# A change to a kernel

A Trainium2 kernel in Tile for eight cores. Each change is traced through the code before it is run; then its result is given, and at the end why.

## The inputs

From the reference program:

~~~python
kernel_name = 'mk_recurrent_d1_jaxref_r4_507147'
~~~

The reference program's inputs, by name, type and shape, before any split over the cores:

~~~text
L0_attn_x: bfloat16 [8, 1024, 256]
L0_attn_input_weights: bfloat16 [256, 256]
L0_attn_xis: bfloat16 [256]
L0_attn_proj_matrix: bfloat16 [256, 256]
L0_ffn_w1_w: bfloat16 [1024, 256]
L0_ffn_w1_s: bfloat16 [1024]
L0_ffn_w2_w: bfloat16 [1024, 256]
L0_ffn_w2_s: bfloat16 [1024]
L0_ffn_h1_w: bfloat16 [1024, 1024]
L0_ffn_h1_s: bfloat16 [1024]
L0_ffn_h2_w: bfloat16 [1024, 1024]
L0_ffn_h2_s: bfloat16 [1024]
L0_ffn_w3_w: bfloat16 [256, 1024]
L0_ffn_w3_s: bfloat16 [256]
~~~

## The kernel

This version passes the check below.

~~~python
import math
import concourse.bass as bass
from concourse import mybir
from concourse.libnrt import logical_to_physical_core_id
from concourse.masks import make_identity
from concourse.replica_groups import get_dma_mask_from_physical
BF = mybir.dt.bfloat16
F32 = mybir.dt.float32
ACT = mybir.ActivationFunctionType
ALU = mybir.AluOpType
ET = mybir.EngineType
CORES = ("core_a", "core_b", "hbm")
CHUNKS = [[0, 1], [2, 3], [4], [5], [6], [7]]
XI = [[0, 1, 2, 3], [4, 6, 5, 7]]
A11, A12, NA22, S1, S2, S3, S4 = range(7)
def input_shard_spec():
    return {
        "L0_attn_x": (CORES, None, None),
        "L0_ffn_h1_w": (("core_a", "core_b"), "hbm"),
        "L0_ffn_h2_w": (("core_a", "core_b"), "hbm"),
        "L0_ffn_h2_s": (("core_a", "core_b"),),
        "L0_ffn_w3_w": (None, CORES),
        "L0_attn_input_weights": (CORES, None),
    }
def kernel(tc, ins, outs):
    nc = tc.nc
    x, out = ins["L0_attn_x"], outs[0]
    w1, w2 = ins["L0_ffn_w1_w"], ins["L0_ffn_w2_w"]
    h1w, h2w, w3 = ins["L0_ffn_h1_w"], ins["L0_ffn_h2_w"], ins["L0_ffn_w3_w"]
    xis = ins["L0_attn_xis"]
    V, G, S, PE = nc.vector, nc.gpsimd, nc.scalar, nc.tensor
    with (
        tc.sbuf_pool(name="const", bufs=1) as cp,
        tc.sbuf_pool(name="work", bufs=2) as wp,
        tc.psum_pool(name="ps", bufs=8) as pp,
    ):
        def ps_f32():
            return pp.tile([128, 512], F32, name="ps", tag="ps")
        def ps_bf():
            return pp.tile([128, 1024], BF, name="psb", tag="ps")
        def flat(ap):
            return ap.rearrange("p a b -> p (a b)")
        ident = cp.tile([128, 128], BF, name="ident")
        x_sb = cp.tile([128, 8, 256], BF, name="x_sb")
        w12_sb = cp.tile([128, 16, 256], BF, name="w12_sb", tag="hB0")
        w1_sb, w2_sb = w12_sb[:, 0:8, :], w12_sb[:, 8:16, :]
        pj_sb = cp.tile([128, 2, 256], BF, name="pj_sb")
        iw_sb = cp.tile([32, 256], BF, name="iw_sb")
        h1_sb = cp.tile([128, 2, 512], BF, name="h1_sb")
        h2_sb = cp.tile([128, 2, 512], BF, name="h2_sb")
        w3_sb = cp.tile([128, 2, 128], BF, name="w3_sb")
        sca_sb = cp.tile([16, 128], BF, name="sca_sb")
        scb_sb = cp.tile([14, 128], BF, name="scb_sb")
        xis_bc = cp.tile([128, 256], BF, name="xis_bc")
        xv = x[0].rearrange("(p i) d -> p i d", i=8)
        w1v = w1.rearrange("(t p) d -> p t d", p=128)
        w2v = w2.rearrange("(t p) d -> p t d", p=128)
        nc.sync.dma_start(out=x_sb[:, 0:2, :], in_=xv[:, 0:2, :])
        S.dma_start(out=x_sb[:, 2:4, :], in_=xv[:, 2:4, :])
        nc.sync.dma_start(out=w1_sb[:, 0:4, :], in_=w1v[:, 0:4, :])
        nc.sync.dma_start(out=x_sb[:, 4:8, :], in_=xv[:, 4:8, :])
        S.dma_start(out=w2_sb[:, 0:4, :], in_=w2v[:, 0:4, :])
        nc.sync.dma_start(out=sca_sb[0:8, :], in_=ins["L0_ffn_w1_s"].rearrange("(t p) -> t p", p=128))
        nc.sync.dma_start(out=sca_sb[8:16, :], in_=ins["L0_ffn_w2_s"].rearrange("(t p) -> t p", p=128))
        nc.sync.dma_start(out=w1_sb[:, 4:8, :], in_=w1v[:, 4:8, :])
        nc.sync.dma_start(out=w2_sb[:, 4:8, :], in_=w2v[:, 4:8, :])
        nc.sync.dma_start(out=h1_sb[:], in_=h1w.rearrange("(h q) k -> q h k", h=2))
        nc.sync.dma_start(out=pj_sb[:], in_=ins["L0_attn_proj_matrix"].rearrange("(t p) d -> p t d", p=128))
        nc.sync.dma_start(out=h2_sb[:], in_=h2w.rearrange("(h q) k -> q h k", h=2))
        pid = nc.sync.partition_id()
        pid_act = S.partition_id()
        zero = cp.tile([128, 512], BF, name="zero")
        V.memset(zero[:], 0.0)
        make_identity(nc, ident[:])
        dummy = cp.tile([128, 1], F32, name="dummy")
        eps = cp.tile([128, 1], F32, name="eps")
        V.memset(eps[:], 1e-5)
        S.activation(dummy[:], zero[:, 0:1], ACT.Sqrt)
        w12T = cp.tile([128, 4, 1024], BF, name="w12T", tag="hB1")
        w1T, w2T = w12T[:, 0:2, :], w12T[:, 2:4, :]
        pjT = cp.tile([128, 2, 256], BF, name="pjT")
        iwT = cp.tile([128, 2, 32], BF, name="iwT")
        mine = [cp.tile([128, 1792 + 320 * l], BF, name=f"mine{l}") for l in range(2)]
        ev = [cp.tile([128, 8, 1792 + 320 * l], BF, name=f"ev{l}") for l in range(2)]
        recv = [cp.tile([128, 7, 256 * len(c)], BF, name=f"recv{n}") for n, c in enumerate(CHUNKS)]
        sca = cp.tile([128, 16], F32, name="sca")
        scb = cp.tile([128, 14], F32, name="scb")
        bias2 = cp.tile([128, 2], F32, name="bias2")
        nhab = cp.tile([128, 256], BF, name="nhab")
        xn = cp.tile([128, 8, 256], BF, name="xn", tag="xn")
        y_sb = [cp.tile([128, 256 * len(c)], BF, name=f"y{n}") for n, c in enumerate(CHUNKS)]
        xnT = [cp.tile([128, 2, 512], BF, name=f"xnT{g}") for g in range(2)]
        xsq = [cp.tile([128, 512], BF, name=f"xsq{g}") for g in range(2)]
        feat = [cp.tile([128, 2, 512], BF, name=f"feat{g}") for g in range(2)]
        s_sb = [cp.tile([128, 4, 256], BF, name=f"s{g}") for g in range(2)]
        hA = [cp.tile([128, 8, 512], BF, name=f"hA{g}", tag=f"hA{g}") for g in range(2)]
        def tr(ps_ap, in_ap):
            n = in_ap.shape[0]
            PE.transpose(ps_ap, in_ap, ident[:n, :n])
        mvs, rss = [], []
        sts = {}
        def ln_bn(t):
            sts[t] = wp.tile([128, 6], F32, name=f"st{t}", bufs=1)
            V.bn_stats(sts[t][:], x_sb[:, t, :])
        def ln_rstd(g):
            mv = cp.tile([128, 4, 2], F32, name=f"mv{g}")
            for i in range(4):
                V.bn_aggr(mv[:, i, :], sts[4 * g + i][:])
            rs = cp.tile([128, 4], F32, name=f"rs{g}")
            S.activation(rs[:], mv[:, :, 1], ACT.Sqrt, bias=eps[:])
            mvs.append(mv)
            rss.append(rs)
        def ln_recip(g):
            V.reciprocal(rss[g][:], rss[g][:])
        def ln_norm(g, i, eng):
            mv, rs = mvs[g], rss[g]
            o, xi = xn[:, 4 * g + i, :], x_sb[:, 4 * g + i, :]
            eng.tensor_scalar(o, xi, mv[:, i, 0:1], rs[:, i : i + 1], ALU.subtract, ALU.mult)
        def xn_transpose(g, eng):
            ps = ps_bf()
            for i in range(4):
                for kt in range(2):
                    tr(ps[:, kt * 512 + i * 128 : kt * 512 + (i + 1) * 128],
                       xn[:, XI[g][i], kt * 128 : (kt + 1) * 128])
            if eng is S:
                S.copy(flat(xnT[g][:]), ps[:])
            else:
                V.tensor_copy(flat(xnT[g][:]), ps[:])
        def w_transpose(src, dst, half, eng):
            ps = ps_bf()
            for kt in range(2):
                for i in range(4):
                    tr(ps[:, kt * 512 + i * 128 : kt * 512 + (i + 1) * 128],
                       src[:, 4 * half + i, kt * 128 : (kt + 1) * 128])
            o = dst[:, :, half * 512 : (half + 1) * 512]
            iv = ps[:].rearrange("p (a b) -> p a b", a=2)
            if eng is S:
                S.copy(o, iv)
            else:
                V.tensor_copy(o, iv)
        raws = {}
        def h_transpose(l, src):
            ps = ps_bf()
            for k in range(4):
                for h in range(2):
                    o = (2 * k + h) * 128
                    tr(ps[:, o : o + 128], src[:, h, k * 128 : (k + 1) * 128])
            raws[l] = cp.tile([128, 1024], BF, name=f"raw{l}", tag="raw")
            V.tensor_copy(raws[l][:], ps[:])
        def h_pieces(l, eng):
            m = mine[l][:, 0:1792].rearrange("p (a b) -> p a b", a=7)
            def blkv(b):
                return m[:, b, :].rearrange("p (k c) -> p k c", k=2)
            rv = raws[l][:].rearrange("p (j c h r) -> p h c j r", j=2, c=2, h=2)
            a11, a12, a21, a22 = rv[:, 0, 0], rv[:, 0, 1], rv[:, 1, 0], rv[:, 1, 1]
            eng.tensor_copy(blkv(A11), a11)
            eng.tensor_copy(blkv(A12), a12)
            eng.tensor_tensor(blkv(S1), a21, a22, ALU.add)
            eng.tensor_tensor(blkv(S3), a11, a21, ALU.subtract)
            eng.tensor_tensor(blkv(S2), blkv(S1), a11, ALU.subtract)
            eng.tensor_scalar(blkv(NA22), a22, -1.0, None, ALU.mult)
            eng.tensor_tensor(blkv(S4), a12, blkv(S2), ALU.subtract)
        def stage1_mm(g, i):
            pa, pb = ps_f32(), ps_f32()
            for kt in range(2):
                PE.matmul(pa[:], w1T[:, kt, i * 128 : (i + 1) * 128], xnT[g][:, kt, :],
                          start=kt == 0, stop=kt == 1)
            for kt in range(2):
                PE.matmul(pb[:], w2T[:, kt, i * 128 : (i + 1) * 128], xnT[g][:, kt, :],
                          start=kt == 0, stop=kt == 1)
            return pa, pb
        def stage1_post(g, i, pab):
            pa, pb = pab
            sil = wp.tile([128, 512], F32, name="sil", bufs=2)
            S.activation(sil[:], pa[:], ACT.Silu, scale=sca[:, i : i + 1])
            V.scalar_tensor_tensor(hA[g][:, i, :], pb[:], sca[:, 8 + i : 9 + i], sil[:], ALU.mult, ALU.mult)
        def stage1_tile(g, i):
            stage1_post(g, i, stage1_mm(g, i))
        Ts = {}
        def t_tiles(key):
            Ts[key] = [wp.tile([128, 4, 256], BF, name=f"T{n}") for n in range(4)]
        def t_ops(key, src, k0):
            t1, t2, t3, t4 = (t[:, k0 : k0 + 2, :] for t in Ts[key])
            sv = src[:].rearrange("p (k h) n -> p h k n", h=2)[:, :, k0 : k0 + 2, :]
            b11, b12, b21, b22 = sv[:, 0, :, 0:256], sv[:, 0, :, 256:512], sv[:, 1, :, 0:256], sv[:, 1, :, 256:512]
            V.tensor_tensor(t1, b12, b11, ALU.subtract)
            V.tensor_tensor(t2, b22, t1, ALU.subtract)
            V.tensor_tensor(t3, b22, b12, ALU.subtract)
            V.tensor_tensor(t4, t2, b21, ALU.subtract)
        def unit(l, g, src, dst, key, ts, c0, w):
            n = len(ts)
            T1, T2, T3, T4 = (t[:, :, c0 : c0 + w] for t in Ts[key])
            sv = src[:].rearrange("p (k h) n -> p h k n", h=2)
            B11, B21 = sv[:, 0, :, c0 : c0 + w], sv[:, 1, :, c0 : c0 + w]
            B22 = sv[:, 1, :, 256 + c0 : 256 + c0 + w]
            P, Q, R, W = ps_f32(), ps_f32(), ps_f32(), ps_f32()
            e = ev[l][:, :, 0:1792].rearrange("p r (b k c) -> p r b k c", b=7, k=2)
            def mm(bank, blk, rhs, first):
                for ti, t in enumerate(ts):
                    for kt in range(4):
                        PE.matmul(bank[:, ti * w : (ti + 1) * w], e[:, 2 * t + kt // 2, blk, kt % 2, :],
                                  rhs[:, kt, :], start=first and ti == 0 and kt == 0, stop=True,
                                  skip_group_check=True)
            def act(half, c, ap, tis=None):
                if l:
                    a, b = (0, n) if tis is None else (tis[0], tis[-1] + 1)
                    o = dst[:].rearrange("p (k h) n -> p h k n", h=2)[:, half, ts[a] : ts[b - 1] + 1, c + c0 : c + c0 + w]
                    S.activation(o, ap[:, a * w : b * w].rearrange("p (k n) -> p k n", k=b - a), ACT.Gelu)
                    return
                for ti, t in enumerate(ts):
                    if tis is None or ti in tis:
                        j = 2 * t + half
                        S.activation(dst[:, j, c + c0 : c + c0 + w], ap[:, ti * w : (ti + 1) * w], ACT.Gelu,
                                     scale=scb[:, j : j + 1])
            m1 = wp.tile([128, 512], F32, name="m1", bufs=1)
            u2 = wp.tile([128, 512], F32, name="u2")
            u3 = wp.tile([128, 512], F32, name="u3", bufs=1)
            c22 = wp.tile([128, 512], F32, name="c22", bufs=1)
            mm(P, A11, B11, True)
            V.tensor_copy(m1[:], P[:])
            mm(Q, S2, T2, True)
            V.tensor_tensor(u2[:], Q[:], m1[:], ALU.add)
            mm(P, A12, B21, False)
            act(0, 0, P)
            yield
            mm(Q, S3, T3, False)
            V.tensor_tensor(u3[:], Q[:], m1[:], ALU.add)
            yield
            mm(R, S1, T1, True)
            V.tensor_tensor(c22[:], R[:], u3[:], ALU.add)
            act(1, 256, c22)
            yield
            mm(W, NA22, T4, True)
            V.tensor_tensor(u3[:], W[:], u3[:], ALU.add)
            act(1, 0, u3)
            yield
            mm(R, S4, B22, False)
            for hh in range(2):
                V.tensor_tensor(u2[:, hh * 256 : (hh + 1) * 256], R[:, hh * 256 : (hh + 1) * 256],
                                u2[:, hh * 256 : (hh + 1) * 256], ALU.add)
                act(0, 256, u2, range(hh * n // 2, (hh + 1) * n // 2))
        def run(*a, mid=()):
            for n, _ in enumerate(unit(*a)):
                if n < len(mid):
                    mid[n]()
        def feats_mm(g):
            sq1 = wp.tile([128, 512], BF, name="sq1")
            G.tensor_tensor(xsq[g][:], xnT[g][:, 0, :], xnT[g][:, 0, :], ALU.mult)
            G.tensor_tensor(sq1[:], xnT[g][:, 1, :], xnT[g][:, 1, :], ALU.mult)
            G.tensor_tensor(xsq[g][:], xsq[g][:], sq1[:], ALU.add)
        def feats(g):
            for r in range(2):
                ps = ps_f32()
                for kt in range(2):
                    PE.matmul(ps[:], pjT[:, kt, r * 128 : (r + 1) * 128], xnT[g][:, kt, :],
                              start=kt == 0, stop=False)
                PE.matmul(ps[:], nhab[:, r * 128 : (r + 1) * 128], xsq[g][:], start=False, stop=True)
                S.activation(feat[g][:, r, :], ps[:], ACT.Exp, scale=scb[:, 10 + r : 11 + r])
        def attn(g):
            for t2 in range(2):
                ps = ps_f32()
                for t in range(2):
                    for r in range(2):
                        PE.matmul(ps[:, t * 256 : (t + 1) * 256],
                                  feat[g][:, r, (2 * t2 + t) * 128 : (2 * t2 + t + 1) * 128],
                                  ev[1][:, :, 2048 + 32 * r : 2080 + 32 * r], start=r == 0, stop=r == 1)
                V.tensor_copy(flat(s_sb[g][:, 2 * t2 : 2 * t2 + 2, :]), ps[:])
        EVEN, ODD = (0, 2, 4, 6), (1, 3, 5, 7)
        def last_mm(t, hsrc, ks, ps=None, d0=0, d1=256):
            first = ps is None
            if first:
                ps = ps_f32()
            for n, kt in enumerate(ks):
                PE.matmul(ps[:, d0:d1], hsrc[:, kt, t * 128 : (t + 1) * 128],
                          ev[1][:, kt, 1792 + d0 : 1792 + d1],
                          start=first and n == 0, stop=not first and n == len(ks) - 1, skip_group_check=True)
            return ps
        def last_a(g, t, ps, d0=0, d1=256):
            n = d1 - d0
            th = wp.tile([128, n], F32, name=f"th{n}")
            qq = wp.tile([128, n], F32, name=f"qq{n}")
            S.activation(th[:], ps[:, d0:d1], ACT.Tanh, scale=0.5)
            V.tensor_tensor(qq[:], ps[:, d0:d1], s_sb[g][:, t, d0:d1], ALU.mult)
            return th, qq, d0, d1
        def last_b(g, t, tq):
            th, qq, d0, d1 = tq
            sg = wp.tile([128, d1 - d0], BF, name=f"sg{d1 - d0}")
            V.scalar_tensor_tensor(sg[:], th[:], 1.0, qq[:], ALU.add, ALU.mult)
            return sg, d0, d1
        def last_c(g, t, sgd):
            sg, d0, d1 = sgd
            tt = XI[g][t]
            n = next(n for n, c in enumerate(CHUNKS) if tt in c)
            o = CHUNKS[n].index(tt) * 256
            V.tensor_tensor(y_sb[n][:, o + d0 : o + d1], sg[:], x_sb[:, tt, d0:d1], ALU.add)
        def last2_a(g, tiles, hsrc):
            pss = [last_mm(t, hsrc, ODD, last_mm(t, hsrc, EVEN)) for t in tiles]
            return [last_a(g, t, ps) for t, ps in zip(tiles, pss)]
        def last2_b(g, tiles, tqs):
            sgs = [last_b(g, t, tq) for t, tq in zip(tiles, tqs)]
            for t, sg in zip(tiles, sgs):
                last_c(g, t, sg)
        with tc.collective(
            replica_groups=[list(range(8))],
            shared_outs=[e[:] for e in ev] + [r[:] for r in recv],
            sems=2 + len(CHUNKS),
        ) as cc:
            def gather(l):
                cc.remote_dma_broadcast_einops(
                    ev[l][:], mine[l][:], remote_sem=cc.sems[l],
                    repeat="R p f -> S p R f",
                )
            def gather_wait(l):
                cc.wait_inc(cc.sems[l], 16, acquire=[ev[l][:]])
            def send(cs):
                for arm in tc.SwitchCoreId([ET.Pool]):
                    r = arm.logical % 8
                    dst = logical_to_physical_core_id(arm.logical - r, arm.node_id_4)
                    inc = 0
                    for q in range(1, 8):
                        src = logical_to_physical_core_id(arm.logical - r + q, arm.node_id_4)
                        inc += get_dma_mask_from_physical(src, dst).bit_count()
                    for c in cs:
                        if r:
                            cc.remote_dma(
                                recv[c][:, r - 1, :], y_sb[c][:], remote_sem=cc.sems[2 + c],
                                pid=dst % 8, routing_id=arm.pa.rid,
                                dma_engine_mask=get_dma_mask_from_physical(int(arm) % 128, dst),
                            )
                        else:
                            cc.wait_inc(cc.sems[2 + c], inc, acquire=[recv[c][:]])
            def store(c):
                n = len(CHUNKS[c])
                t0 = CHUNKS[c][0]
                ov = out.rearrange("r (p i) d -> p r i d", i=8)[:, :, t0 : t0 + n, :]
                S.dma_start(out=ov[:, 0], in_=y_sb[c][:].rearrange("p (i d) -> p i d", i=n), cond=pid_act == 0)
                nc.sync.dma_start(out=ov[:, 1:8],
                                  in_=recv[c][:].rearrange("p r (i d) -> p r i d", i=n),
                                  cond=pid == 0)
            with tc.manual_schedule(engines={ET.PE, ET.Activation, ET.DVE, ET.Pool}):
                ps = ps_f32()
                for i in range(7):
                    PE.matmul(ps[:], zero[:, 0:128], zero[:], start=True, stop=True)
                for t in range(4):
                    ln_bn(t)
                ln_rstd(0)
                ln_recip(0)
                G.dma_start(out=scb_sb[0:8, :], in_=ins["L0_ffn_h1_s"].rearrange("(t p) -> t p", p=128))
                G.dma_start(out=scb_sb[8:10, :], in_=ins["L0_ffn_h2_s"].rearrange("(t p) -> t p", p=128))
                G.dma_start(out=scb_sb[10:12, :], in_=xis.rearrange("(t p) -> t p", p=128))
                G.dma_start(out=scb_sb[12:14, :], in_=ins["L0_ffn_w3_s"].rearrange("(t p) -> t p", p=128))
                G.dma_start(out=iw_sb[:], in_=ins["L0_attn_input_weights"][:, :])
                G.dma_start(out=w3_sb[:], in_=w3.rearrange("(t p) k -> p t k", p=128))
                G.dma_start(out=xis_bc[:], in_=xis.rearrange("(o d) -> o d", o=1).to_broadcast([128, 256]))
                for i in range(4):
                    ln_norm(0, i, V)
                w_transpose(w1_sb, w1T, 0, S)
                w_transpose(w2_sb, w2T, 0, S)
                pst = ps_bf()
                tr(pst[:, :16], sca_sb[:])
                xn_transpose(0, V)
                w_transpose(w1_sb, w1T, 1, S)
                for t in range(4, 8):
                    ln_bn(t)
                ln_rstd(1)
                ln_recip(1)
                V.tensor_copy(sca[:], pst[:, :16])
                m0 = stage1_mm(0, 0)
                w_transpose(w2_sb, w2T, 1, V)
                m1 = stage1_mm(0, 1)
                h_transpose(0, h1_sb)
                m2 = stage1_mm(0, 2)
                for i, m in enumerate((m0, m1, m2)):
                    stage1_post(0, i, m)
                for i in range(4):
                    ln_norm(1, i, G)
                h_pieces(0, G)
                gather(0)
                stage1_tile(0, 3)
                stage1_tile(0, 4)
                pst = ps_bf()
                tr(pst[:, :14], scb_sb[:])
                V.tensor_copy(scb[:], pst[:, :14])
                V.tensor_scalar(bias2[:], scb[:, 10:12], 2.0, -math.log(512.0), ALU.mult, ALU.add)
                for t in range(2):
                    V.tensor_scalar(h2_sb[:, t, :], h2_sb[:, t, :], scb[:, 8 + t : 9 + t], None, ALU.mult)
                for t in range(2):
                    V.tensor_scalar(w3_sb[:, t, :], w3_sb[:, t, :], scb[:, 12 + t : 13 + t], None, ALU.mult)
                stage1_tile(0, 5)
                xn_transpose(1, S)
                stage1_tile(0, 6)
                stage1_tile(0, 7)
                feats_mm(0)
                feats_mm(1)
                G.tensor_scalar(nhab[:], xis_bc[:], -0.5, None, ALU.mult)
                t_tiles("A0")
                iwsq = cp.tile([128, 2, 32], BF, name="iwsq")
                for i in range(8):
                    stage1_tile(1, i)
                    if i == 0:
                        t_ops("A0", hA[0], 0)
                    if i == 1:
                        t_ops("A0", hA[0], 2)
                    if i == 2:
                        h_transpose(1, h2_sb)
                    if i == 4:
                        ps = ps_bf()
                        for kt in range(2):
                            for n in range(2):
                                o = kt * 256 + n * 128
                                tr(ps[:, o : o + 128], pj_sb[:, n, kt * 128 : (kt + 1) * 128])
                            tr(ps[:, 512 + kt * 32 : 544 + kt * 32], iw_sb[:, kt * 128 : (kt + 1) * 128])
                        V.tensor_copy(flat(pjT[:]), ps[:, 0:512])
                        V.tensor_copy(flat(iwT[:]), ps[:, 512:576])
                        V.tensor_tensor(iwsq[:], iwT[:], iwT[:], ALU.mult)
                        V.tensor_tensor(iwsq[:, 0, :], iwsq[:, 0, :], iwsq[:, 1, :], ALU.add)
                    if i == 5:
                        ps = ps_bf()
                        for t in range(2):
                            tr(ps[:, t * 128 : (t + 1) * 128], w3_sb[:, t, :])
                        V.tensor_copy(mine[1][:, 1792:2048], ps[:, 0:256])
                h_pieces(1, G)
                gather_wait(0)
                hB = [cp.tile([128, 8, 512], BF, name=f"hB{g}", tag=f"hB{g}") for g in range(2)]
                ps = ps_f32()
                for r in range(2):
                    o = ps[:, r * 32 : (r + 1) * 32]
                    for kt in range(2):
                        PE.matmul(o, pjT[:, kt, r * 128 : (r + 1) * 128], iwT[:, kt, :], start=kt == 0, stop=False)
                    PE.matmul(o, nhab[:, r * 128 : (r + 1) * 128], iwsq[:, 0, :], start=False, stop=True)
                for r in range(2):
                    S.activation(mine[1][:, 2048 + 32 * r : 2080 + 32 * r], ps[:, r * 32 : (r + 1) * 32], ACT.Exp,
                                 scale=scb[:, 10 + r : 11 + r], bias=bias2[:, r : r + 1])
                gather(1)
                gather_wait(1)
                feats(0)
                feats(1)
                U0, U1, ALL = (0, 1), (2, 3), (0, 1, 2, 3)
                t_tiles("A1")
                run(0, 0, hA[0], hB[0], "A0", U0, 0, 256, mid=[lambda: t_ops("A1", hA[1], 0)])
                run(0, 0, hA[0], hB[0], "A0", U1, 0, 256, mid=[lambda: t_ops("A1", hA[1], 2)])
                t_tiles("B0")
                run(0, 1, hA[1], hB[1], "A1", U0, 0, 256, mid=[lambda: t_ops("B0", hB[0], 0)])
                run(0, 1, hA[1], hB[1], "A1", U1, 0, 256, mid=[lambda: t_ops("B0", hB[0], 2)])
                hC = [cp.tile([128, 8, 512], BF, name=f"hC{g}", tag=f"hA{g}") for g in range(2)]
                t_tiles("B1")
                run(1, 0, hB[0], hC[0], "B0", U0, 0, 256, mid=[lambda: t_ops("B1", hB[1], 0), lambda: None, lambda: attn(0)])
                run(1, 0, hB[0], hC[0], "B0", U1, 0, 256, mid=[lambda: t_ops("B1", hB[1], 2), lambda: None, lambda: attn(1)])
                ua = unit(1, 1, hB[1], hC[1], "B1", ALL, 0, 128)
                ub = unit(1, 1, hB[1], hC[1], "B1", ALL, 128, 128)
                next(ua)
                t01 = last2_a(0, (0, 1), hC[0])
                next(ua)
                next(ua)
                next(ua)
                last2_b(0, (0, 1), t01)
                t23 = last2_a(0, (2, 3), hC[0])
                next(ua, None)
                next(ub)
                last2_b(0, (2, 3), t23)
                t45 = last2_a(1, (0, 2), hC[1])
                next(ub)
                s4 = last_b(1, 0, t45[0])
                s5 = last_b(1, 2, t45[1])
                next(ub)
                last_c(1, 0, s4)
                last_c(1, 2, s5)
                next(ub)
                next(ub, None)
                q1 = last_a(1, 1, last_mm(1, hC[1], ODD, last_mm(1, hC[1], EVEN)))
                p3 = last_mm(3, hC[1], ODD, None, 0, 128)
                p4 = last_mm(3, hC[1], ODD, None, 128, 256)
                s1 = last_b(1, 1, q1)
                q3 = last_a(1, 3, last_mm(3, hC[1], EVEN, p3, 0, 128), 0, 128)
                last_c(1, 1, s1)
                q4 = last_a(1, 3, last_mm(3, hC[1], EVEN, p4, 128, 256), 128, 256)
                s3 = last_b(1, 3, q3)
                s4 = last_b(1, 3, q4)
                last_c(1, 3, s3)
                last_c(1, 3, s4)
            for cs in ([0], [1], [2, 3], [4, 5]):
                send(cs)
                for c in cs:
                    store(c)
~~~

## The check

Each version is built for the chip and then run in the instruction-level simulator with its race detector on. The run must end, and the outputs must be finite and agree with the reference within bounds. A version can fail by a data race, a semaphore race, a deadlock, NaN or inf, wrong values, a read of memory that it has not written, or a refusal by the build. The simulator fills memory that was never written with NaN and refuses most reads of bytes that still belong to an earlier tile. Tile gives a tile its slot at its first write; tiles of one tag take their slots in the order in which the code first writes them, while other ready work may be reordered; a deadlock over slots is found when the kernel is built.

## Change 1, to the kernel above

~~~diff
--- before.py
+++ after.py
@@ -187,7 +187,7 @@
             V.tensor_tensor(t2, b22, t1, ALU.subtract)
             V.tensor_tensor(t3, b22, b12, ALU.subtract)
             V.tensor_tensor(t4, t2, b21, ALU.subtract)
-        def unit(l, g, src, dst, key, ts, c0, w):
+        def unit(l, g, src, dst, key, ts, c0, w, fin=False):
             n = len(ts)
             T1, T2, T3, T4 = (t[:, :, c0 : c0 + w] for t in Ts[key])
             sv = src[:].rearrange("p (k h) n -> p h k n", h=2)
@@ -216,6 +216,7 @@
             u2 = wp.tile([128, 512], F32, name="u2")
             u3 = wp.tile([128, 512], F32, name="u3", bufs=1)
             c22 = wp.tile([128, 512], F32, name="c22", bufs=1)
+            c21 = wp.tile([128, 512], F32, name="u3", bufs=1) if fin else None
             mm(P, A11, B11, True)
             V.tensor_copy(m1[:], P[:])
             mm(Q, S2, T2, True)
@@ -226,19 +227,31 @@
             mm(Q, S3, T3, False)
             V.tensor_tensor(u3[:], Q[:], m1[:], ALU.add)
             yield
-            mm(R, S1, T1, True)
-            V.tensor_tensor(c22[:], R[:], u3[:], ALU.add)
-            act(1, 256, c22)
+            def q22():
+                mm(R, S1, T1, True)
+                V.tensor_tensor(c22[:], R[:], u3[:], ALU.add)
+                if not fin:
+                    act(1, 256, c22)
+            def q21():
+                mm(W, NA22, T4, True)
+                c = c21 if fin else u3
+                V.tensor_tensor(c[:], W[:], u3[:], ALU.add)
+                act(1, 0, c)
+            (q21 if fin else q22)()
             yield
-            mm(W, NA22, T4, True)
-            V.tensor_tensor(u3[:], W[:], u3[:], ALU.add)
-            act(1, 0, u3)
+            (q22 if fin else q21)()
             yield
+            if fin:
+                act(1, 256, c22)
             mm(R, S4, B22, False)
-            for hh in range(2):
-                V.tensor_tensor(u2[:, hh * 256 : (hh + 1) * 256], R[:, hh * 256 : (hh + 1) * 256],
-                                u2[:, hh * 256 : (hh + 1) * 256], ALU.add)
-                act(0, 256, u2, range(hh * n // 2, (hh + 1) * n // 2))
+            m = 4 if fin else 2
+            cw = 512 // m
+            for hh in range(m):
+                V.tensor_tensor(u2[:, hh * cw : (hh + 1) * cw], R[:, hh * cw : (hh + 1) * cw],
+                                u2[:, hh * cw : (hh + 1) * cw], ALU.add)
+                act(0, 256, u2, range(hh * n // m, (hh + 1) * n // m))
+                if fin and hh == 1:
+                    yield
         def run(*a, mid=()):
             for n, _ in enumerate(unit(*a)):
                 if n < len(mid):
@@ -447,7 +460,7 @@
                 run(1, 0, hB[0], hC[0], "B0", U0, 0, 256, mid=[lambda: t_ops("B1", hB[1], 0), lambda: None, lambda: attn(0)])
                 run(1, 0, hB[0], hC[0], "B0", U1, 0, 256, mid=[lambda: t_ops("B1", hB[1], 2), lambda: None, lambda: attn(1)])
                 ua = unit(1, 1, hB[1], hC[1], "B1", ALL, 0, 128)
-                ub = unit(1, 1, hB[1], hC[1], "B1", ALL, 128, 128)
+                ub = unit(1, 1, hB[1], hC[1], "B1", ALL, 128, 128, True)
                 next(ua)
                 t01 = last2_a(0, (0, 1), hC[0])
                 next(ua)
@@ -466,13 +479,15 @@
                 last_c(1, 0, s4)
                 last_c(1, 2, s5)
                 next(ub)
+                p1 = last_mm(1, hC[1], ODD, last_mm(1, hC[1], EVEN))
+                next(ub)
+                q1 = last_a(1, 1, p1)
                 next(ub, None)
-                q1 = last_a(1, 1, last_mm(1, hC[1], ODD, last_mm(1, hC[1], EVEN)))
+                s1 = last_b(1, 1, q1)
                 p3 = last_mm(3, hC[1], ODD, None, 0, 128)
                 p4 = last_mm(3, hC[1], ODD, None, 128, 256)
-                s1 = last_b(1, 1, q1)
+                last_c(1, 1, s1)
                 q3 = last_a(1, 3, last_mm(3, hC[1], EVEN, p3, 0, 128), 0, 128)
-                last_c(1, 1, s1)
                 q4 = last_a(1, 3, last_mm(3, hC[1], EVEN, p4, 128, 256), 128, 256)
                 s3 = last_b(1, 3, q3)
                 s4 = last_b(1, 3, q4)
~~~

### Trace

1. The diff, hunk by hunk.
 - `unit` gains `fin=False`.
 - A tile `c21 = wp.tile([128, 512], F32, name="u3", bufs=1) if fin else None` appears, in pool `wp`.
 - The blocks for C22 (R, S1, T1) and C21 (W, NA22, T4) become `q22` and `q21`. Under `fin` they swap order, `q21` writes `c21` rather than `u3`, and `act(1, 256, c22)` moves behind the fourth yield.
 - The closing loop takes `m` pieces, 4 under `fin` and 2 otherwise, with a fifth yield at `hh == 1`.
 - `ub` is built with `True`.
 - The tail calls one more `next(ub)`, issues `p1` and `q1` earlier, and moves `s1` and `last_c(1, 1, s1)`.

2. Non-`fin` units: is anything altered? `m = 4 if fin else 2` gives `cw = 256` and the ranges `range(hh * n // 2, ...)` as before. `(q21 if fin else q22)()` calls `q22`, then the second call runs `q21`. With `fin` false, `q21` picks `c = u3`, and `q22` ends with `act(1, 256, c22)`. The instruction sequence and the four yields are the old ones, so every unit except `ub` is the same.

3. Yield count for `ub`. Under `fin` the yields come after `act(0, 0, P)`, after the write of `u3`, after `q21`, after `q22`, and at `hh == 1`: five. The tail calls are: one before `last2_b(0, (2, 3), t23)`, one after `t45`, one after `s4`/`s5`, one after `last_c(1, 2, s5)`, one after `p1`, then `next(ub, None)`. The sixth call runs `hh` 2 and 3 and ends the generator. The counts match, and no `StopIteration` escapes.

4. Does `p1` read columns of `hC[1]` that are already written in issue order? `last_mm(1, ...)` takes `hsrc[:, kt, 128:256]`, even `kt` then odd.
 - With `c0 = 128`, `w = 128`, `act(0, 0, P)` writes half 0, columns 128 to 256, in call 1.
 - `act(1, 0, c)` writes half 1, the same columns, in call 3.
 - `p1` comes after call 4, so both writers precede it in the code and Tile orders the read behind them.
 - `p3`, `p4` read odd `kt`, columns 384 to 512. `act(1, 256, c22)` writes them in call 5. Their even counterparts come from the closing loop, finished in call 6, and are read only in `q3` and `q4`.

 The reads are covered.

5. Closing loop under `fin`: `n = 4`, `m = 4`, `cw = 128 = w`. For `hh = 0` the slice is 0 to 128 and `range(0, 1)`. For `hh = 3` it is 384 to 512 and `range(3, 4)`. In `act` with `l = 1`, `a, b = hh, hh + 1`, so `dst` covers one k and `ap` 128 columns split with `k=1`. The shapes agree.

6. PSUM accumulation in R. `mm(R, S1, T1, True)` opens the bank. `c22` reads R before `mm(R, S4, B22, False)` adds to it, in call 4 against call 5. W is opened by `mm(W, NA22, T4, True)`. On the Trainium skill's PSUM page, a start flag clears the bits of the whole bank, and here each bank is opened once by its first matmul, so the sums stand. W is now first written before R. Both take slots of tag `ps`, with 8 slots. At that stage P and Q have no reader left beyond the early ones, and the pending results of `t45` are already consumed in issue order, so no cycle arises there.

7. Operands of the new instruction: `V.tensor_tensor(c[:], W[:], u3[:], ALU.add)` has one PSUM input and one SBUF input, both fp32. The skill's PSUM page permits one PSUM tensor input on VectorE. It is legal.

8. Which slot does `c21` take? The pool is `wp`, and the tile carries no `tag`. Tags follow the name: `ev` and `T{n}` are built in comprehensions with distinct names and are alive together, two `ev` with `cp` at `bufs=1` and four `T{n}` with `wp` at `bufs=2`, so a name without a tag must be its own tag. `c21` is named "u3", as is `u3 = wp.tile([128, 512], F32, name="u3", bufs=1)`. Both therefore belong to tag "u3", which has one slot of 2048 bytes per partition.

9. Could the two tiles take turns in that one slot? Trace `ub`, with `ua` already finished:
 - call 2: `V.tensor_tensor(u3[:], Q[:], m1[:], ALU.add)` is the first write of `ub`'s `u3`. It takes the slot after `ua`'s `u3` is released by its last reader, `act(1, 0, u3)`.
 - call 3: `V.tensor_tensor(c21[:], W[:], u3[:], ALU.add)` is the first write of `c21`. It needs the slot, which is `u3`'s until every access to `u3` is over.
 - accesses to `u3` still to come: this very instruction reads `u3[:]`, and in call 4 `V.tensor_tensor(c22[:], R[:], u3[:], ALU.add)` reads it again.

 The release of `u3` depends on all its accessors. One accessor is the instruction waiting for the slot, and another stands behind it on VectorE in a `manual_schedule` block with `ET.DVE` fixed. So the `c21` add waits for the release, and the release waits for the `c21` add and the `c22` add.

10. Could either end of the cycle be cut? An in-place add on one tile, as in the old `V.tensor_tensor(u3[:], W[:], u3[:], ALU.add)`, needs no new slot, but here `c21` is a separate tile object. A second slot would break the cycle, but both calls say `bufs=1`. Reordering cannot help: the first reader of `u3` that blocks is the allocating instruction itself. The cycle is there whatever the timing.

11. Remaining tail: `q1` after call 5 reads `p1` and `s_sb[1]`, written by `attn(1)` well before. `s1` follows `q1`, and `last_c(1, 1, s1)` follows `s1`. The sends and stores are untouched, and no semaphore changes.

12. Weighing: the order of reads and writes, the accumulation flags, the shapes and the yields all hold. The fault is the shared tag "u3" with one slot while `u3` is still needed by the write that allocates `c21` and by `c22` after it. It is certain on every schedule, and slot cycles are found when the kernel is built, so nothing later is met first. The forecast is a deadlock over the slot.

Verdict before the run: it deadlocks (chance of passing: 3 in 100).

### Result

The version deadlocked.

~~~text
concourse.bass_interp.DeadlockException: Deadlock detected!
Tile u3_1285 (needed by I-1406, InstTensorTensor from kernel.py::238) is waiting for a slot of tag 'u3' (without tag= or offset=, a tile's tag is its name) of pool 'work' (bufs=1); all of that tag's slots are held by u3_1283.
If the tiles on a line above must be live at the same time, raise bufs= for their tag or give some of them another tag.
Core 0, ins I-1407, InstActivation from kernel.py::208 deadlocked waiting for instruction I-1406, InstTensorTensor from kernel.py::238 to complete in instruction I-1407
Core 0, ins I-1408, InstTensorTensor from kernel.py::308 deadlocked waiting for instruction I-1406, InstTensorTensor from kernel.py::238 to start in instruction I-1408
Core 0, ins I-1409, InstTensorTensor from kernel.py::308 deadlocked waiting for instruction I-1408, InstTensorTensor from kernel.py::308 to start in instruction I-1409
Core 0, ins I-1426, InstTensorTensor from kernel.py::232 deadlocked waiting for instruction I-1409, InstTensorTensor from kernel.py::308 to start in instruction I-1426
Core 0, ins I-1432, InstMatmult from kernel.py::287 deadlocked waiting for instruction I-1407, InstActivation from kernel.py::208 to complete in instruction I-1432
Core 0, ins I-1433, InstMatmult from kernel.py::287 deadlocked waiting for instruction I-1407, InstActivation from kernel.py::208 to complete in instruction I-1433
Core 0, ins I-1433, InstMatmult from kernel.py::287 deadlocked waiting for instruction I-1432, InstMatmult from kernel.py::287 to start in instruction I-1433
Core 0, ins I-1434, InstMatmult from kernel.py::287 deadlocked waiting for instruction I-1433, InstMatmult from kernel.py::287 to start in instruction I-1434
Core 0, ins I-1435, InstMatmult from kernel.py::287 deadlocked waitin
~~~

## Trying a fix

Step 9 found it: I-1406 (line 238, the `c21` add) needs u3_1285's slot, held by u3_1283, which it and I-1426 (line 232) still read. `c21` needs other bytes; `m1`'s 2048 are free after call 2, and a new tag would overfill SBUF.

~~~diff
--- before.py
+++ after.py
@@ -217,5 +217,5 @@
             u3 = wp.tile([128, 512], F32, name="u3", bufs=1)
             c22 = wp.tile([128, 512], F32, name="c22", bufs=1)
-            c21 = wp.tile([128, 512], F32, name="u3", bufs=1) if fin else None
+            c21 = wp.tile([128, 512], F32, name="c21", tag="m1", bufs=1) if fin else None
             mm(P, A11, B11, True)
             V.tensor_copy(m1[:], P[:])
~~~

The last reader of `m1` in `ub` is the `u3` add of call 2, before `c21` is first written in call 3, and no later unit wants the tag, so no cycle remains. Shape and `bufs` match, so SBUF does not grow. The PSUM tiles alive in the tail stay below eight. What is left is a fault in the reordered tail that the deadlock hid; the reads of `p1`, `p3` and `p4` follow their writers. Chance of passing: 93 in 100.

The patched version passed the check.

The pass confirms that `c21` can take the slot of `m1` and that the reordered tail holds in the simulator; the patched version was not run on a chip. The patch cures the cycle and keeps the whole change. It adds no wait on another engine: `m1` is written and last read earlier on VectorE, the engine that writes `c21`. The try's claim that a new tag would overfill SBUF was not run. `bufs=2` on both `u3` calls would need the same extra 2048 bytes.

## Why change 1 failed

The rule is that a tile's first write needs a free slot of its tag, and that without `tag=` or `offset=` the tag is the name, as the message says. A slot is released only after all accesses to its tile, so a first write that reads the holder of its tag's only slot waits for itself. Before the change the add wrote `u3` in place and asked for no slot.

On a chip. The build stops while the instructions are being ordered, so no program exists and nothing reaches a chip.

The trace in hindsight. The forecast before the first run was right. Steps 8 and 9 decided it: step 8 put both tiles under one tag with one slot, and step 9 found that the allocating add is itself a reader of the tile that holds it.

Step 8 inferred the default tag from names in the code; the message states it. The patched version keeps the new yields, the swapped blocks and the earlier `p1`, so its pass supports steps 3 to 6 and 11 in the simulator.

To carry over. When an in-place update becomes a write to a new tile, check whether all slots of the new tile's tag, which is its name when no `tag=` or `offset=` is given, are held by tiles that this very instruction or a later one still uses. A tile whose last use is already past can lend its tag instead.
